# A change to a kernel

A Trainium2 kernel in raw Bass. Each change is traced through the code before it is run; then its result is given, and at the end why.

## The inputs

The reference program's inputs, by name, type and shape:

~~~text
x: float32 [30000, 128]
src: int32 [30000]
dst: int32 [30000]
node_vec1: float32 [30000, 1]
L0_gnn_W_fc: float32 [128, 128]
L0_gnn_gamma: float32 [128]
L0_gnn_beta: float32 [128]
L1_gnn_W1: float32 [256, 128]
L1_gnn_b1: float32 [128]
L1_gnn_W2: float32 [128, 1]
L1_gnn_b2: float32 [1]
L1_gnn_gamma: float32 [128]
L1_gnn_beta: float32 [128]
~~~

## The kernel

This version passes the check below. Parts that the changes do not touch are left out, as marked.

~~~python
from contextlib import ExitStack
import concourse.bass as bass
from concourse import mybir
F32 = mybir.dt.float32
BF16 = mybir.dt.bfloat16
I32 = mybir.dt.int32
ALU = mybir.AluOpType
ACT = mybir.ActivationFunctionType
P = 128
EPS = 1e-5
N_CONSTS = 12
BN_STEPS = 7
BANK_PAIR = [0, 2, 4, 6, 2]
ACT_NORM_FROM = 3
BIG = 1.6e38
PEELED = 2
ROWS = 125
TPC = 4
CHUNK = ROWS * TPC
ESLOTS = 3
NPART = 120
TPN = 5
NSLOTS = 5
def later(k, n):
    return not isinstance(k, int) or k >= n
def pipeline(eng, count, slots, *stages):
    def step(k, u, i):
        for lag, fn in stages:
            if later(k, lag) and (not isinstance(k, int) or k - lag < count):
                fn(k - lag, (u - lag) % slots, i + (u - lag) // slots)
    for k in range(PEELED * slots):
        step(k, k % slots, k // slots)
    with eng.Fori(PEELED, count // slots) as i:
        for u in range(slots):
            step(i * slots + u, u, i)
    for k in range(count, count + max(lag for lag, _ in stages)):
        step(k, k % slots, k // slots)
def loads_done(i):
    return 16 * (i + 1)
def gnn_two_layers(nc, x, src, dst, snorm, w_fc, gamma0, beta0, w1, b1, w2, b2, gamma1, beta1, out):
    N, D = x.shape
    E = src.shape[0]
    assert N == E and D == P and E % (CHUNK * ESLOTS) == 0
    EC = E // CHUNK
    ET = E // ROWS
    PER_PART = N // NPART
    NCH = PER_PART // TPN
    EROWS = E // NPART
    HALVES = EROWS // ROWS
    assert HALVES == 2 and NCH % NSLOTS == 0 and PER_PART * NPART == N
    keep_dram = nc.dram_tensor("keep_scratch", (E,), BF16, kind="Internal").ap()
    gate_dram = nc.dram_tensor("gate_scratch", (E,), BF16, kind="Internal").ap()
    hout_dram = nc.dram_tensor("hout_scratch", (N, D), F32, kind="Internal").ap()
    x1_dram = nc.dram_tensor("x1_scratch", (N, D), F32, kind="Internal").ap()
    agg_dram = nc.dram_tensor("agg_scratch", (N, D), F32, kind="Internal").ap()
    def node_chunk(table, c):
        return table.rearrange("(p j) f -> p j f", p=NPART)[:, bass.ds(c * TPN, TPN), :]
    with ExitStack() as ctx:
        def sb(name, shape, dt=F32):
            return ctx.enter_context(nc.sbuf_tensor(name, shape, dt))
        def sem(name):
            return ctx.enter_context(nc.semaphore(name))
        def sems(name, n):
            return [sem(f"{name}{i}") for i in range(n)]
        psum = ctx.enter_context(nc.psum_tensor("psum", [P, 8 * 512], F32))
        banks = [psum[:, 512 * i:512 * (i + 1)] for i in range(8)]
        CW = TPN * D
        node_table = sb("node_table", [P, NCH * CW])
        def node_cols(c):
            return node_table[:, bass.ds(c * CW, TPN * NPART)]
        def node_rows(c):
            return node_table[0:NPART, bass.ds(c * CW, CW)].rearrange("p (j f) -> p j f", f=D)
        def node_row(c, j):
            return node_table[0:NPART, bass.ds(c * CW + j * D, D)]
        ARENA = 16400
        arena = sb("arena", [P, ARENA])
        def carve(sizes):
            at, views = 0, []
            for n in sizes:
                views.append(arena[:, at:at + n])
                at += n
            assert at <= ARENA, at
            return views
        SRC, DST, END = range(3)
        idx_all = sb("idx_all", [P, EC + ESLOTS, 3, TPC], I32)
        idx_now = sb("idx_now", [P, ESLOTS, 3, TPC], I32)
        ident = sb("ident", [P, P])
# ... lines 88 to 96 left out
        g1_row = sb("g1_row", [NPART, D])
        be1_row = sb("be1_row", [NPART, D])
        snorm_sb = sb("snorm_sb", [NPART, PER_PART])
        A = carve([EROWS] * 9)
        src_i, dst_i, nxt_i, prv_i = (a[0:NPART].bitcast(I32) for a in A[0:4])
        src_f, dst_f, same_f, end_f = (a[0:NPART] for a in A[4:8])
        bf = A[8][0:NPART].bitcast(BF16)
        keep_b, gate_b = bf[:, 0:EROWS], bf[:, EROWS:2 * EROWS]
        ZER = max(TPN, TPC) * D
        V = carve([TPC * D] * 9 + [CHUNK] * 5 + [CHUNK + 1] * 3 + [CHUNK] * 9 + [CHUNK // 2] * 3 + [ZER])
        rows_s = [v.rearrange("p (t f) -> p t f", f=D) for v in V[0:3]]
        rows_d = [v.rearrange("p (t f) -> p t f", f=D) for v in V[3:6]]
        rows_y = [v.rearrange("p (t f) -> p t f", f=D) for v in V[6:9]]
# ... lines 110 to 112 left out
        den, num, y_t = V[19:22], V[22:25], V[25]
        hid, att_w = V[12], V[13]
        msg = V[17]
        aggT = V[19:22]
        gate_t = [v.bitcast(BF16) for v in V[26:29]]
        zeros = V[29]
        NV = carve([TPN * D] * (4 * NSLOTS) + [PER_PART * 6] + [PER_PART] * 6)
        relu_c, exp_c = ([v[:, 0:TPN * NPART] for v in NV[NSLOTS * i:NSLOTS * (i + 1)]] for i in (1, 2))
        nview = [v[0:NPART].rearrange("p (j f) -> p j f", f=D) for v in NV[0:4 * NSLOTS]]
        nx, nv, ne, no = (nview[NSLOTS * i:NSLOTS * (i + 1)] for i in range(4))
        st1 = NV[20][0:NPART].rearrange("p (j s) -> p j s", s=6)
        m_s, m_d, v_s, v_q, rstd1, mb1 = (v[0:NPART] for v in NV[21:27])
        st0 = sb("st0", [P, 2 * NCH, 6])
        st3 = sb("st3", [NPART, NSLOTS, TPN, 6])
        st2 = sb("st2", [NPART, NSLOTS, TPN, 6])
        mvA, mvB = (sb(n, [NPART, NSLOTS, TPN, 2]) for n in ("mvA", "mvB"))
# ... lines 129 to 139 left out
        gates_stored = sem("gates_stored")
        zeros_ready = sem("zeros_ready")
        hout_zeroed = sem("hout_zeroed")
        agg_zeroed = sem("agg_zeroed")
        block = ctx.enter_context(nc.Block())
        def edge_sems(n):
            return dict(
                gathered=sems(f"gathered{n}_", ESLOTS), gates=sems(f"gates{n}_", ESLOTS),
                scattered=sems(f"scattered{n}_", ESLOTS), staged=sem(f"staged{n}"),
                turned=sem(f"turned{n}"), copied=sem(f"copied{n}"), product=sem(f"product{n}"),
                zs_copied=sem(f"zs_copied{n}"), weight=sem(f"weight{n}"), y_turned=sem(f"y_turned{n}"),
                y_rows=sem(f"y_rows{n}"), y_ready=sem(f"y_ready{n}"), logit=sem(f"logit{n}"))
        L0, L1 = edge_sems(0), edge_sems(1)
        e_ready, carry_ready, gmax_ready, delta_ready = (sem(s) for s in ("e_ready", "carry_ready", "gmax_ready", "delta_ready"))
        act_step, exps_ready, w_ready, den_ready, num_ready = (sem(s) for s in ("act_step", "exps_ready", "w_ready", "den_ready", "num_ready"))
# ... lines 155 to 169 left out
        def _(sp):
            col = lambda v: v.rearrange("(p o) -> p o", o=1)
            loads = [(src_i, src.rearrange("(p j) -> p j", p=NPART)),
# ... lines 173 to 175 left out
                     (g0_col, col(gamma0)), (be0_col, col(beta0)),
                     (g1_row[:, :], gamma1.partition_broadcast(NPART)),
                     (be1_row[:, :], beta1.partition_broadcast(NPART)),
                     (snorm_sb[:, :], snorm.rearrange("(p j) o -> p (j o)", p=NPART))]
            assert len(loads) == N_CONSTS
            for to, fr in loads:
                sp.dma_start(to, fr).then_inc(consts, 16)
            sp.wait_ge(minus_one, 1)
            last = (NPART - 1) * EROWS
            sp.dma_start(nxt_i[0:NPART - 1, :], dst[1:last + 1].rearrange("(p j) -> p j", j=EROWS)).then_inc(shifted, 16)
            sp.dma_start(nxt_i[NPART - 1:NPART, 0:EROWS - 1], dst[last + 1:E].rearrange("(p j) -> p j", p=1)).then_inc(shifted, 16)
            sp.dma_start(prv_i[0:1, 1:EROWS], dst[0:EROWS - 1].rearrange("(p j) -> p j", p=1)).then_inc(shifted, 16)
            sp.dma_start(prv_i[1:NPART, :], dst[EROWS - 1:E - 1].rearrange("(p j) -> p j", j=EROWS)).then_inc(shifted, 16)
            sp.wait_ge(tables, 6)
            sp.dma_start(keep_dram.rearrange("(p j) -> p j", p=NPART), keep_b).then_inc(gates_stored, 16)
            sp.dma_start(gate_dram.rearrange("(p j) -> p j", p=NPART), gate_b).then_inc(gates_stored, 16)
            sp.wait_ge(gates_stored, 32)
            sp.wait_ge(zeros_ready, 1)
            def gate_load(L, table, used, zero=None):
                def step(k, u, i):
                    if later(k, ESLOTS):
                        sp.wait_ge(used, k - ESLOTS + 1)
                    sp.dma_start(gate_t[u][:, 0:CHUNK], table[bass.ds(k * CHUNK, CHUNK)].partition_broadcast(P)).then_inc(L["gates"][u], 16)
                    if zero is not None:
                        sp.dma_start(zero[bass.ds(k * CHUNK, CHUNK), :].rearrange("(p t) f -> p t f", t=TPN),
                                     zeros[0:CHUNK // TPN, 0:CW].rearrange("p (t f) -> p t f", f=D)).then_inc(agg_zeroed, 16)
                return step
            pipeline(sp, EC, ESLOTS, (0, gate_load(L0, gate_dram, gmax_ready, agg_dram)))
            for u in range(ESLOTS):
                sp.wait_ge(L0["scattered"][u], 16 * TPC * (EC // ESLOTS))
            def hout_load(c, u, i):
                if later(c, NSLOTS):
                    sp.wait_ge(scaled, c - NSLOTS + 1)
                sp.dma_start(nx[u], node_chunk(hout_dram, c)).then_inc(hout_loaded[u], 16)
            pipeline(sp, NCH, NSLOTS, (0, hout_load))
            def x_load(c, u, i):
# ... lines 212 to 216 left out
            with sp.Fori(0, NCH) as c:
                sp.wait_ge(norm_dve, c + 1)
                sp.wait_ge(norm_act, c + 1)
                sp.dma_start(node_chunk(x1_dram, c), node_rows(c)).then_inc(x1_stored, 16)
            pipeline(sp, EC, ESLOTS, (0, gate_load(L1, keep_dram, L1["y_ready"])))
            for u in range(ESLOTS):
                sp.wait_ge(L1["scattered"][u], 16 * TPC * (EC // ESLOTS))
            def agg_load(c, u, i):
                if later(c, NSLOTS):
                    sp.wait_ge(n2["normA"], c - NSLOTS + 1)
                sp.dma_start(nx[u], node_chunk(agg_dram, c)).then_inc(agg_loaded[u], 16)
# ... lines 228 to 234 left out
        def _(pool):
            pool.memset(nxt_i, -1)
            pool.memset(prv_i, -1).then_inc(minus_one, 1)
            pool.memset(zeros, 0.0).then_inc(zeros_ready, 1)
            pool.memset(ident[:, :], 0.0).then_inc(ident_zero, 1)
            pool.wait_ge(ident_zero, 1)
            pool.affine_select(out=ident[:, :], in_=ident[:, :], compare_op=ALU.not_equal, fill=1.0, base=0,
                               pattern=[[-1, P]], channel_multiplier=1).then_inc(ident_ready, 1)
            def gather(L, table, k, u, i):
                if later(k, ESLOTS):
                    pool.wait_ge(L["turned"], k - ESLOTS + 1)
                    pool.nop(nofuse=True)
                if later(k, 2 * ESLOTS):
                    pool.wait_ge(L["scattered"][u], (i - 1) * 16 * TPC)
                pool.tensor_copy(idx_now[0:ROWS, u, :, :],
                                 idx_all[0:ROWS, bass.ds(k, 1), :, :].rearrange("r o n t -> r (o n) t")).then_inc(L["staged"], 1)
                pool.wait_ge(L["staged"], k + 1)
                pool.nop(nofuse=True)
                for t in range(TPC):
                    for n, rows in ((SRC, rows_s), (DST, rows_d)):
                        pool.indirect_dma_start(
                            out=rows[u][0:ROWS, t, :], out_offset=None, in_=table,
                            in_offset=bass.IndirectOffsetOnAxis(ap=idx_now[0:ROWS, u, n, t:t + 1], axis=0),
                        ).then_inc(L["gathered"][u], 16)
            def scatter(L, table, k, u):
                pool.wait_ge(L["y_rows"], k + 1)
                pool.nop(nofuse=True)
                for t in range(TPC):
                    pool.indirect_dma_start(
                        out=table, out_offset=bass.IndirectOffsetOnAxis(ap=idx_now[0:ROWS, u, END, t:t + 1], axis=0),
                        in_=rows_y[u][0:ROWS, t, :], in_offset=None, bounds_check=N - 1, oob_is_err=False,
                    ).then_inc(L["scattered"][u], 16)
            def edge_pass(L, table, result, zeroed, chunks):
                for k in range(PEELED * ESLOTS):
                    gather(L, table, k, k % ESLOTS, k // ESLOTS)
                    if k == ESLOTS:
                        pool.wait_ge(zeroed, 16 * chunks)
                    if k >= ESLOTS:
                        scatter(L, result, k - ESLOTS, k % ESLOTS)
                with pool.Fori(PEELED, EC // ESLOTS) as i:
                    for u in range(ESLOTS):
                        gather(L, table, i * ESLOTS + u, u, i)
                        scatter(L, result, i * ESLOTS + u - ESLOTS, u)
                for u in range(ESLOTS):
                    pool.wait_ge(L["scattered"][u], (EC // ESLOTS - 1) * 16 * TPC)
                    pool.tensor_copy(idx_now[0:ROWS, u, END, :], idx_all[0:ROWS, EC + u, END, :]).then_inc(L["staged"], 1)
                    pool.wait_ge(L["staged"], EC + u + 1)
                    scatter(L, result, EC - ESLOTS + u, u)
            pool.wait_ge(idx_ready, 3)
            pool.wait_ge(gates_stored, 32)
            edge_pass(L0, x, hout_dram, hout_zeroed, NCH)
            pool.wait_ge(x1_stored, 16 * NCH)
            edge_pass(L1, x1_dram, agg_dram, agg_zeroed, EC)
            def add_rows(c, u, i):
                pool.wait_ge(agg_loaded[u], loads_done(i))
                pool.nop(nofuse=True)
                pool.tensor_tensor(nx[u], nx[u], node_rows(c), ALU.add).then_inc(n2["att"], 1)
                if later(c, NSLOTS):
                    pool.wait_ge(n2["mvB"], c - NSLOTS + 1)
                    pool.nop(nofuse=True)
                pool.tensor_tensor(ne[u], node_rows(c), be1_row[:, :].unsqueeze(1).to_broadcast([NPART, TPN, D]), ALU.add).then_inc(n2["xb"], 1)
            pipeline(pool, NCH, NSLOTS, (0, add_rows))
        @block.tensor
        def _(pe):
# ... lines 299 to 301 left out
            for n, tab in enumerate((src_f, dst_f, end_f)):
                for h in range(HALVES):
                    mm = pe.transpose(banks[n][0:ROWS, h * NPART:(h + 1) * NPART],
                                      tab[:, h * ROWS:(h + 1) * ROWS], ident[0:NPART, 0:NPART])
                mm.then_inc(idx_turned, 1)
            pe.transpose(banks[3][:, 0:P], w_fc_sb[:, :], ident[:, :]).then_inc(idx_turned, 1)
            def turn(L, k, u, i):
                pe.wait_ge(L["gathered"][u], (i + 1) * 32 * TPC)
                if later(k, 1):
                    pe.wait_ge(L["copied"], k)
                for bank, rows in ((0, rows_s), (1, rows_d)):
                    for t in range(TPC):
                        mm = pe.transpose(banks[bank][:, t * ROWS:(t + 1) * ROWS], rows[u][0:ROWS, t, :], ident[0:ROWS, 0:ROWS])
                mm.then_inc(L["turned"], 1)
            def turn_back(L, k, ys):
                pe.wait_ge(L["y_ready"], k + 1)
                if later(k, 1):
                    pe.wait_ge(L["y_rows"], k)
                for t in range(TPC):
                    mm = pe.transpose(banks[4][0:ROWS, t * D:(t + 1) * D], ys[:, t * ROWS:(t + 1) * ROWS], ident[:, :])
                mm.then_inc(L["y_turned"], 1)
            def step0(k, u, i):
                turn(L0, k, u, i)
                pe.wait_ge(L0["copied"], k + 1)
                if later(k, 1):
                    pe.wait_ge(L0["zs_copied"], k)
                    pe.wait_ge(e_ready, k)
                pe.matmul(banks[2][:, 0:CHUNK], w_fcT[:, :], xsT, start=True, stop=True)
                pe.matmul(banks[3][:, 0:CHUNK], w_fcT[:, :], xdT, start=True, stop=True).then_inc(L0["product"], 1)
                if later(k, 1):
                    turn_back(L0, k - 1, y_t)
            pe.wait_ge(idx_ready, 4)
            pipeline(pe, EC, ESLOTS, (0, step0))
            turn_back(L0, EC - 1, y_t)
            def turn_nodes(c, u, i):
                pe.wait_ge(scaled, c + 1)
                if later(c, 2):
                    pe.wait_ge(kept, c - 1)
                pair = BANK_PAIR[u]
                for j in range(TPN):
                    mm = pe.transpose(banks[pair + j // 3][:, (j % 3) * NPART:(j % 3 + 1) * NPART],
                                      nv[u][:, j, :], ident[0:NPART, 0:NPART])
                mm.then_inc(node_turned, 1)
            pe.wait_ge(L0["y_rows"], EC)
            pipeline(pe, NCH, NSLOTS, (0, turn_nodes))
            def turn_elu(c, u, i):
# ... lines 348 to 351 left out
                for j in range(TPN):
                    mm = pe.transpose(psum[0:NPART, pair * 512 + j * D:pair * 512 + (j + 1) * D],
                                      relu_c[u][:, j * NPART:(j + 1) * NPART], ident[:, :])
                mm.then_inc(elu_turned, 1)
            pipeline(pe, NCH, NSLOTS, (0, turn_elu))
            def step1(k, u, i):
                turn(L1, k, u, i)
                pe.wait_ge(L1["copied"], k + 1)
                if later(k, 1):
                    pe.wait_ge(L1["zs_copied"], k)
                pe.matmul(banks[2][:, 0:CHUNK], w1_sb[:, 0, :], xsT, start=True, stop=False)
                pe.matmul(banks[2][:, 0:CHUNK], w1_sb[:, 1, :], xdT, start=False, stop=True).then_inc(L1["product"], 1)
                if later(k, 1):
                    turn_back(L1, k - 1, aggT[(u - 1) % ESLOTS])
                pe.wait_ge(L1["zs_copied"], k + 1)
                if later(k, 1):
                    pe.wait_ge(L1["weight"], k)
                pe.matmul(banks[3][:, 0:CHUNK], w2_wide[:, :], hid, start=True, stop=True).then_inc(L1["logit"], 1)
            pe.wait_ge(s_ready, NCH)
            pipeline(pe, EC, ESLOTS, (0, step1))
            turn_back(L1, EC - 1, aggT[(EC - 1) % ESLOTS])
        @block.scalar
        def _(act):
            act.wait_ge(zeros_ready, 1)
            with act.Fori(0, NCH) as c:
                act.dma_start(node_chunk(hout_dram, c), zeros[0:NPART, 0:CW].rearrange("p (j f) -> p j f", f=D)).then_inc(hout_zeroed, 16)
            def copy_in(L, k, free, lag):
                act.wait_ge(L["turned"], k + 1)
                if later(k, lag):
                    act.wait_ge(free, k + 1 - lag)
                act.copy(xsT, banks[0][:, 0:CHUNK])
                act.copy(xdT, banks[1][:, 0:CHUNK]).then_inc(L["copied"], 1)
            def copy_rows(L, k, u, i):
                act.wait_ge(L["y_turned"], k + 1)
                if later(k, ESLOTS):
                    act.wait_ge(L["scattered"][u], i * 16 * TPC)
                act.copy(rows_y[u][0:ROWS], banks[4][0:ROWS, :].rearrange("p (t f) -> p t f", f=D)).then_inc(L["y_rows"], 1)
            def step0(k, u, i):
                copy_in(L0, k, L0["product"], 1)
                act.wait_ge(L0["product"], k + 1)
                if later(k, 1):
                    act.wait_ge(w_ready, k)
                act.copy(zsT, banks[2][:, 0:CHUNK]).then_inc(L0["zs_copied"], 1)
                if later(k, 1):
                    copy_rows(L0, k - 1, (u - 1) % ESLOTS, i if u else i - 1)
                act.wait_ge(delta_ready, k + 1)
                if later(k, 1):
                    act.wait_ge(num_ready, k)
                act.activation(c_t, delta, ACT.Relu).then_inc(act_step, 1)
                act.activation(ex_t, delta, ACT.Relu, scale=-1.0).then_inc(act_step, 1)
                act.wait_ge(act_step, 2 * k + 2)
                act.activation(c_t, c_t, ACT.Exp, scale=-1.0)
                act.activation(ex_t, ex_t, ACT.Exp, scale=-1.0).then_inc(exps_ready, 1)
            pipeline(act, EC, ESLOTS, (0, step0))
            copy_rows(L0, EC - 1, (EC - 1) % ESLOTS, EC // ESLOTS - 1)
            def keep_cols(c, u, i):
                act.wait_ge(node_turned, c + 1)
                pair = BANK_PAIR[u]
                act.copy(node_table[:, bass.ds(c * CW, 3 * NPART)], banks[pair][:, 0:3 * NPART])
                act.copy(node_table[:, bass.ds(c * CW + 3 * NPART, 2 * NPART)], banks[pair + 1][:, 0:2 * NPART]).then_inc(kept, 1)
            pipeline(act, NCH, NSLOTS, (0, keep_cols))
            act.wait_ge(bn_step, 1)
# ... lines 414 to 431 left out
            def step1(k, u, i):
                copy_in(L1, k, msg_ready, 1)
                act.wait_ge(L1["product"], k + 1)
                if later(k, 1):
                    act.wait_ge(L1["logit"], k)
                act.activation(hid, banks[2][:, 0:CHUNK], ACT.Relu, bias=b1_col).then_inc(L1["zs_copied"], 1)
                if later(k, 1):
                    copy_rows(L1, k - 1, (u - 1) % ESLOTS, i if u else i - 1)
                act.wait_ge(L1["logit"], k + 1)
                if later(k, 1):
                    act.wait_ge(msg_ready, k)
                act.activation(att_w, banks[3][:, 0:CHUNK], ACT.Sigmoid, bias=b2_col).then_inc(L1["weight"], 1)
            act.wait_ge(x1_stored, 16 * NCH)
            pipeline(act, EC, ESLOTS, (0, step1))
            copy_rows(L1, EC - 1, (EC - 1) % ESLOTS, EC // ESLOTS - 1)
            def root(mv, rs, ready, done):
                def stage(c, u, i):
                    act.wait_ge(ready, c + 1)
                    act.activation(rs[:, u, :], mv[:, u, :, 1:2].rearrange("p j o -> p (j o)"), ACT.Sqrt, bias=eps_n[:, :]).then_inc(done, 1)
                return stage
# ... lines 452 to 468 left out
        def _(dve):
# ... lines 470 to 488 left out
                last.then_inc(idx_ready, 1)
            dve.wait_ge(idx_turned, 4)
            dve.tensor_copy(w_fcT[:, :], banks[3][:, 0:P]).then_inc(idx_ready, 1)
            dve.wait_ge(gates_stored, 32)
            dve.wait_ge(idx_ready, 4)
            dve.memset(gmax[0][:, 0:1], -BIG).then_inc(carry_ready, 1)
            def step0(k, u, i):
                dve.wait_ge(L0["zs_copied"], k + 1)
                dve.tensor_tensor(e_t, banks[3][:, 0:CHUNK], zsT, ALU.mult).then_inc(e_ready, 1)
                prev = gmax[(u - 1) % ESLOTS]
                first = not later(k, 1)
                if not first:
                    dve.wait_ge(gmax_ready, k)
                    dve.tensor_copy(gmax[u][:, 0:1], prev[:, CHUNK:CHUNK + 1]).then_inc(carry_ready, 1)
                dve.wait_ge(e_ready, k + 1)
                dve.wait_ge(L0["gates"][u], loads_done(i))
                dve.tensor_tensor_scan(gmax[u][:, 1:CHUNK + 1], e_t, gate_t[u][:, 0:CHUNK],
                                       -BIG if first else prev[:, CHUNK:CHUNK + 1], ALU.max, ALU.min).then_inc(gmax_ready, 1)
                dve.wait_ge(carry_ready, k + 1)
                dve.wait_ge(gmax_ready, k + 1)
                dve.tensor_tensor(delta, e_t, gmax[u][:, 0:CHUNK], ALU.subtract).then_inc(delta_ready, 1)
                dve.wait_ge(exps_ready, k + 1)
                d, dp = den[u], den[(u - 1) % ESLOTS]
                q, qp = num[u], num[(u - 1) % ESLOTS]
                dve.tensor_tensor(e_t, ex_t, zsT, ALU.mult).then_inc(w_ready, 1)
                dve.tensor_tensor_scan(d, c_t, ex_t, 0.0 if first else dp[:, CHUNK - 1:CHUNK], ALU.mult, ALU.add).then_inc(den_ready, 1)
                dve.wait_ge(w_ready, k + 1)
                dve.tensor_tensor_scan(q, c_t, e_t, 0.0 if first else qp[:, CHUNK - 1:CHUNK], ALU.mult, ALU.add).then_inc(num_ready, 1)
                dve.wait_ge(den_ready, k + 1)
                dve.wait_ge(num_ready, k + 1)
                if later(k, 1):
                    dve.wait_ge(L0["y_turned"], k)
                dve.reciprocal(y_t, d).then_inc(rec_ready, 1)
                dve.wait_ge(rec_ready, k + 1)
                dve.tensor_tensor(y_t, q, y_t, ALU.mult).then_inc(L0["y_ready"], 1)
            pipeline(dve, EC, ESLOTS, (0, step0))
            HALF = TPN * NPART // 2
            def stats(c, u, i):
                dve.wait_ge(kept, c + 1)
                for h in range(2):
                    last = dve.bn_stats(st0[:, bass.ds(2 * c + h, 1), :].rearrange("p o s -> p (o s)"),
                                        node_table[:, bass.ds(c * CW + h * HALF, HALF)])
                last.then_inc(stats0, 1)
# ... lines 532 to 585 left out
            def step1(k, u, i):
                dve.wait_ge(L1["weight"], k + 1)
                if later(k, 1):
                    dve.wait_ge(L1["y_ready"], k)
                dve.tensor_tensor(msg, att_w, xsT, ALU.mult).then_inc(msg_ready, 1)
                dve.wait_ge(msg_ready, k + 1)
                dve.wait_ge(L1["gates"][u], loads_done(i))
                if later(k, ESLOTS):
                    dve.wait_ge(L1["y_turned"], k - ESLOTS + 1)
                dve.tensor_tensor_scan(aggT[u], gate_t[u][:, 0:CHUNK], msg,
                                       0.0 if not later(k, 1) else aggT[(u - 1) % ESLOTS][:, CHUNK - 1:CHUNK], ALU.mult, ALU.add).then_inc(L1["y_ready"], 1)
            pipeline(dve, EC, ESLOTS, (0, step1))
            def row_stats(rows, st, mv, c, u, st_sem, mv_sem):
                for j in range(TPN):
                    last = dve.bn_stats(st[:, u, j, :], rows[:, j, :])
# ... lines 601 to 610 left out
                def stage(c, u, i):
                    dve.wait_ge(sd_sem, c + 1)
                    dve.reciprocal(rs[:, u, :], rs[:, u, :]).then_inc(rs_sem, 1)
                    dve.wait_ge(rs_sem, c + 1)
                    dve.scalar_tensor_tensor(out=mb[:, u, :], in0=mv[:, u, :, 0:1].rearrange("p j o -> p (j o)"), scalar=-1.0,
                                             in1=rs[:, u, :], op0=ALU.mult, op1=ALU.mult).then_inc(mb_sem, 1)
# ... lines 617 to 627 left out
_INS = ["x", "src", "dst", "node_vec1", "L0_gnn_W_fc", "L0_gnn_gamma", "L0_gnn_beta", "L1_gnn_W1", "L1_gnn_b1",
        "L1_gnn_W2", "L1_gnn_b2", "L1_gnn_gamma", "L1_gnn_beta"]
def kernel(**inputs):
# ... lines 631 to 636 left out
    for name in _INS:
        a = _np.ascontiguousarray(inputs[name])
        arrays[f"in_{name}"] = a
        args.append(nc.dram_tensor(f"in_{name}", a.shape, _mybir.dt.from_np(a.dtype), kind="ExternalInput").ap())
    out = nc.dram_tensor("out_0", inputs["x"].shape, _mybir.dt.float32, kind="ExternalOutput").ap()
# ... lines 642 to 645 left out
~~~

## The check

Each version is built for the chip and then run in the instruction-level simulator with its race detector on. The run must end, and the outputs must be finite and agree with the reference within bounds. A version can fail by a data race, a semaphore race, a deadlock, NaN or inf, wrong values, a read of memory that it has not written, or a refusal by the build. The simulator fills memory that was never written with NaN and refuses most reads of bytes that still belong to an earlier tile.

## Change 1, to the kernel above

~~~diff
--- before.py
+++ after.py
@@ -10,6 +10,7 @@
 EPS = 1e-5
 N_CONSTS = 12
 BN_STEPS = 7
+X_PARTS = 5
 BANK_PAIR = [0, 2, 4, 6, 2]
 ACT_NORM_FROM = 3
 BIG = 1.6e38
@@ -20,6 +21,8 @@
 ESLOTS = 3
 NPART = 120
 TPN = 5
+WINDOW = 4
+WARM = 6
 NSLOTS = 5
 def later(k, n):
     return not isinstance(k, int) or k >= n
@@ -47,14 +50,17 @@
     NCH = PER_PART // TPN
     EROWS = E // NPART
     HALVES = EROWS // ROWS
+    assert PER_PART == HALVES * ROWS
     assert HALVES == 2 and NCH % NSLOTS == 0 and PER_PART * NPART == N
     keep_dram = nc.dram_tensor("keep_scratch", (E,), BF16, kind="Internal").ap()
     gate_dram = nc.dram_tensor("gate_scratch", (E,), BF16, kind="Internal").ap()
     hout_dram = nc.dram_tensor("hout_scratch", (N, D), F32, kind="Internal").ap()
     x1_dram = nc.dram_tensor("x1_scratch", (N, D), F32, kind="Internal").ap()
     agg_dram = nc.dram_tensor("agg_scratch", (N, D), F32, kind="Internal").ap()
+    rel_dram = nc.dram_tensor("rel_scratch", (E,), F32, kind="Internal").ap()
+    first_dram = nc.dram_tensor("first_scratch", (ET,), I32, kind="Internal").ap()
     def node_chunk(table, c):
-        return table.rearrange("(p j) f -> p j f", p=NPART)[:, bass.ds(c * TPN, TPN), :]
+        return table[bass.ds(c * TPN * NPART, TPN * NPART), :].rearrange("(j p) f -> p j f", p=NPART)
     with ExitStack() as ctx:
         def sb(name, shape, dt=F32):
             return ctx.enter_context(nc.sbuf_tensor(name, shape, dt))
@@ -72,7 +78,7 @@
             return node_table[0:NPART, bass.ds(c * CW, CW)].rearrange("p (j f) -> p j f", f=D)
         def node_row(c, j):
             return node_table[0:NPART, bass.ds(c * CW + j * D, D)]
-        ARENA = 16400
+        ARENA = 18100
         arena = sb("arena", [P, ARENA])
         def carve(sizes):
             at, views = 0, []
@@ -97,13 +103,23 @@
         g1_row = sb("g1_row", [NPART, D])
         be1_row = sb("be1_row", [NPART, D])
         snorm_sb = sb("snorm_sb", [NPART, PER_PART])
-        A = carve([EROWS] * 9)
+        first_row = sb("first_row", [1, ET], I32)
+        flag = sb("flag", [1, 1], I32)
+        flag_f = sb("flag_f", [1, 1])
+        win_i = sb("win_i", [NPART, WINDOW], I32)
+        win_f = sb("win_f", [NPART, WINDOW])
+        tcol = [sb(f"tcol{i}", [NPART, HALVES]) for i in range(7)]
+        tcol_i = [sb(f"tcol_i{i}", [NPART, HALVES], I32) for i in range(2)]
+        rel_max = sb("rel_max", [NPART, 1])
+        A = carve([EROWS] * 11)
+        snorm_in = A[10][0:ROWS, 0:HALVES * NPART].rearrange("p (h q) -> p h q", h=HALVES)
+        rel_f = A[9][0:NPART]
         src_i, dst_i, nxt_i, prv_i = (a[0:NPART].bitcast(I32) for a in A[0:4])
         src_f, dst_f, same_f, end_f = (a[0:NPART] for a in A[4:8])
         bf = A[8][0:NPART].bitcast(BF16)
         keep_b, gate_b = bf[:, 0:EROWS], bf[:, EROWS:2 * EROWS]
         ZER = max(TPN, TPC) * D
-        V = carve([TPC * D] * 9 + [CHUNK] * 5 + [CHUNK + 1] * 3 + [CHUNK] * 9 + [CHUNK // 2] * 3 + [ZER])
+        V = carve([TPC * D] * 9 + [CHUNK] * 5 + [CHUNK + 1] * 3 + [CHUNK] * 9 + [CHUNK // 2] * 3 + [ZER] + [CHUNK] * ESLOTS + [WINDOW * CHUNK])
         rows_s = [v.rearrange("p (t f) -> p t f", f=D) for v in V[0:3]]
         rows_d = [v.rearrange("p (t f) -> p t f", f=D) for v in V[3:6]]
         rows_y = [v.rearrange("p (t f) -> p t f", f=D) for v in V[6:9]]
@@ -116,13 +132,15 @@
         aggT = V[19:22]
         gate_t = [v.bitcast(BF16) for v in V[26:29]]
         zeros = V[29]
-        NV = carve([TPN * D] * (4 * NSLOTS) + [PER_PART * 6] + [PER_PART] * 6)
+        rel_t = [v[0:NPART] for v in V[30:33]]
+        onehot = V[33][0:NPART].rearrange("p (w e) -> p w e", w=WINDOW)
+        NV = carve([TPN * D] * (4 * NSLOTS) + [PER_PART * 6] + [PER_PART] * 6 + [2 * NCH * 6])
         relu_c, exp_c = ([v[:, 0:TPN * NPART] for v in NV[NSLOTS * i:NSLOTS * (i + 1)]] for i in (1, 2))
         nview = [v[0:NPART].rearrange("p (j f) -> p j f", f=D) for v in NV[0:4 * NSLOTS]]
         nx, nv, ne, no = (nview[NSLOTS * i:NSLOTS * (i + 1)] for i in range(4))
+        st0 = NV[27].rearrange("p (c s) -> p c s", s=6)
         st1 = NV[20][0:NPART].rearrange("p (j s) -> p j s", s=6)
         m_s, m_d, v_s, v_q, rstd1, mb1 = (v[0:NPART] for v in NV[21:27])
-        st0 = sb("st0", [P, 2 * NCH, 6])
         st3 = sb("st3", [NPART, NSLOTS, TPN, 6])
         st2 = sb("st2", [NPART, NSLOTS, TPN, 6])
         mvA, mvB = (sb(n, [NPART, NSLOTS, TPN, 2]) for n in ("mvA", "mvB"))
@@ -141,14 +159,32 @@
         zeros_ready = sem("zeros_ready")
         hout_zeroed = sem("hout_zeroed")
         agg_zeroed = sem("agg_zeroed")
+        first_step = sem("first_step")
+        rel_ready = sem("rel_ready")
+        first_stored = sem("first_stored")
+        first_ready = sem("first_ready")
+        max_turned = sem("max_turned")
+        flag_step = sem("flag_step")
+        win_ready = sem("win_ready")
+        snorm_ready = sem("snorm_ready")
+        x_resident = sem("x_resident")
         block = ctx.enter_context(nc.Block())
+        def by_width(eng, edge_pass):
+            is_narrow = eng.value_load(flag[0:1, 0:1], min_val=0, max_val=1)
+            with eng.If(is_narrow == 1):
+                edge_pass(True)
+            with eng.Else():
+                edge_pass(False)
+        def gathers_dst(L, k, narrow):
+            return not narrow or (L is L0 and isinstance(k, int) and k < WARM)
         def edge_sems(n):
             return dict(
                 gathered=sems(f"gathered{n}_", ESLOTS), gates=sems(f"gates{n}_", ESLOTS),
                 scattered=sems(f"scattered{n}_", ESLOTS), staged=sem(f"staged{n}"),
                 turned=sem(f"turned{n}"), copied=sem(f"copied{n}"), product=sem(f"product{n}"),
                 zs_copied=sem(f"zs_copied{n}"), weight=sem(f"weight{n}"), y_turned=sem(f"y_turned{n}"),
-                y_rows=sem(f"y_rows{n}"), y_ready=sem(f"y_ready{n}"), logit=sem(f"logit{n}"))
+                y_rows=sem(f"y_rows{n}"), y_ready=sem(f"y_ready{n}"), logit=sem(f"logit{n}"),
+                rel=sems(f"rel{n}_", ESLOTS), onehot=sem(f"onehot{n}"), expanded=sem(f"expanded{n}"), expanded_rows=sem(f"expanded_rows{n}"))
         L0, L1 = edge_sems(0), edge_sems(1)
         e_ready, carry_ready, gmax_ready, delta_ready = (sem(s) for s in ("e_ready", "carry_ready", "gmax_ready", "delta_ready"))
         act_step, exps_ready, w_ready, den_ready, num_ready = (sem(s) for s in ("act_step", "exps_ready", "w_ready", "den_ready", "num_ready"))
@@ -176,7 +212,7 @@
                      (g0_col, col(gamma0)), (be0_col, col(beta0)),
                      (g1_row[:, :], gamma1.partition_broadcast(NPART)),
                      (be1_row[:, :], beta1.partition_broadcast(NPART)),
-                     (snorm_sb[:, :], snorm.rearrange("(p j) o -> p (j o)", p=NPART))]
+                     (snorm_in[:, :, :], snorm.rearrange("(q h p) o -> q h (p o)", h=HALVES, p=NPART))]
             assert len(loads) == N_CONSTS
             for to, fr in loads:
                 sp.dma_start(to, fr).then_inc(consts, 16)
@@ -186,21 +222,37 @@
             sp.dma_start(nxt_i[NPART - 1:NPART, 0:EROWS - 1], dst[last + 1:E].rearrange("(p j) -> p j", p=1)).then_inc(shifted, 16)
             sp.dma_start(prv_i[0:1, 1:EROWS], dst[0:EROWS - 1].rearrange("(p j) -> p j", p=1)).then_inc(shifted, 16)
             sp.dma_start(prv_i[1:NPART, :], dst[EROWS - 1:E - 1].rearrange("(p j) -> p j", j=EROWS)).then_inc(shifted, 16)
+            for c in range(X_PARTS):
+                w = PER_PART // X_PARTS
+                sp.dma_start(node_table[0:NPART, c * w * D:(c + 1) * w * D].rearrange("p (t f) -> p t f", f=D),
+                             x[c * w * NPART:(c + 1) * w * NPART, :].rearrange("(t p) f -> p t f", p=NPART)).then_inc(x_resident, 16)
             sp.wait_ge(tables, 6)
             sp.dma_start(keep_dram.rearrange("(p j) -> p j", p=NPART), keep_b).then_inc(gates_stored, 16)
             sp.dma_start(gate_dram.rearrange("(p j) -> p j", p=NPART), gate_b).then_inc(gates_stored, 16)
-            sp.wait_ge(gates_stored, 32)
+            sp.wait_ge(rel_ready, 2)
+            sp.dma_start(rel_dram.rearrange("(p j) -> p j", p=NPART), rel_f).then_inc(gates_stored, 16)
+            sp.dma_start(first_dram.rearrange("(q h) -> q h", h=HALVES), tcol_i[1][:, :]).then_inc(first_stored, 16)
+            sp.wait_ge(first_stored, 16)
+            sp.dma_start(first_row[:, :], first_dram.rearrange("(o t) -> o t", o=1)).then_inc(first_ready, 16)
+            sp.wait_ge(gates_stored, 48)
             sp.wait_ge(zeros_ready, 1)
-            def gate_load(L, table, used, zero=None):
+            def gate_load(L, table, used, zero, narrow):
                 def step(k, u, i):
                     if later(k, ESLOTS):
                         sp.wait_ge(used, k - ESLOTS + 1)
+                        sp.nop(nofuse=True)
                     sp.dma_start(gate_t[u][:, 0:CHUNK], table[bass.ds(k * CHUNK, CHUNK)].partition_broadcast(P)).then_inc(L["gates"][u], 16)
+                    if narrow:
+                        if later(k, ESLOTS):
+                            sp.wait_ge(L["onehot"], k - ESLOTS + 1)
+                            sp.nop(nofuse=True)
+                        sp.dma_start(rel_t[u], rel_dram[bass.ds(k * CHUNK, CHUNK)].partition_broadcast(NPART)).then_inc(L["rel"][u], 16)
                     if zero is not None:
                         sp.dma_start(zero[bass.ds(k * CHUNK, CHUNK), :].rearrange("(p t) f -> p t f", t=TPN),
                                      zeros[0:CHUNK // TPN, 0:CW].rearrange("p (t f) -> p t f", f=D)).then_inc(agg_zeroed, 16)
                 return step
-            pipeline(sp, EC, ESLOTS, (0, gate_load(L0, gate_dram, gmax_ready, agg_dram)))
+            sp.wait_ge(flag_step, 2)
+            by_width(sp, lambda narrow: pipeline(sp, EC, ESLOTS, (0, gate_load(L0, gate_dram, gmax_ready, agg_dram, narrow))))
             for u in range(ESLOTS):
                 sp.wait_ge(L0["scattered"][u], 16 * TPC * (EC // ESLOTS))
             def hout_load(c, u, i):
@@ -218,7 +270,7 @@
                 sp.wait_ge(norm_dve, c + 1)
                 sp.wait_ge(norm_act, c + 1)
                 sp.dma_start(node_chunk(x1_dram, c), node_rows(c)).then_inc(x1_stored, 16)
-            pipeline(sp, EC, ESLOTS, (0, gate_load(L1, keep_dram, L1["y_ready"])))
+            by_width(sp, lambda narrow: pipeline(sp, EC, ESLOTS, (0, gate_load(L1, keep_dram, L1["y_ready"], None, narrow))))
             for u in range(ESLOTS):
                 sp.wait_ge(L1["scattered"][u], 16 * TPC * (EC // ESLOTS))
             def agg_load(c, u, i):
@@ -240,7 +292,8 @@
             pool.wait_ge(ident_zero, 1)
             pool.affine_select(out=ident[:, :], in_=ident[:, :], compare_op=ALU.not_equal, fill=1.0, base=0,
                                pattern=[[-1, P]], channel_multiplier=1).then_inc(ident_ready, 1)
-            def gather(L, table, k, u, i):
+            pool.iota(win_i[:, :], pattern=[[NPART, WINDOW]], base=0, channel_multiplier=1).then_inc(win_ready, 1)
+            def gather(L, table, k, u, i, narrow):
                 if later(k, ESLOTS):
                     pool.wait_ge(L["turned"], k - ESLOTS + 1)
                     pool.nop(nofuse=True)
@@ -250,8 +303,9 @@
                                  idx_all[0:ROWS, bass.ds(k, 1), :, :].rearrange("r o n t -> r (o n) t")).then_inc(L["staged"], 1)
                 pool.wait_ge(L["staged"], k + 1)
                 pool.nop(nofuse=True)
+                ends = [(SRC, rows_s)] + [(DST, rows_d)] * gathers_dst(L, k, narrow)
                 for t in range(TPC):
-                    for n, rows in ((SRC, rows_s), (DST, rows_d)):
+                    for n, rows in ends:
                         pool.indirect_dma_start(
                             out=rows[u][0:ROWS, t, :], out_offset=None, in_=table,
                             in_offset=bass.IndirectOffsetOnAxis(ap=idx_now[0:ROWS, u, n, t:t + 1], axis=0),
@@ -264,16 +318,16 @@
                         out=table, out_offset=bass.IndirectOffsetOnAxis(ap=idx_now[0:ROWS, u, END, t:t + 1], axis=0),
                         in_=rows_y[u][0:ROWS, t, :], in_offset=None, bounds_check=N - 1, oob_is_err=False,
                     ).then_inc(L["scattered"][u], 16)
-            def edge_pass(L, table, result, zeroed, chunks):
+            def edge_pass(L, table, result, zeroed, chunks, narrow):
                 for k in range(PEELED * ESLOTS):
-                    gather(L, table, k, k % ESLOTS, k // ESLOTS)
+                    gather(L, table, k, k % ESLOTS, k // ESLOTS, narrow)
                     if k == ESLOTS:
                         pool.wait_ge(zeroed, 16 * chunks)
                     if k >= ESLOTS:
                         scatter(L, result, k - ESLOTS, k % ESLOTS)
                 with pool.Fori(PEELED, EC // ESLOTS) as i:
                     for u in range(ESLOTS):
-                        gather(L, table, i * ESLOTS + u, u, i)
+                        gather(L, table, i * ESLOTS + u, u, i, narrow)
                         scatter(L, result, i * ESLOTS + u - ESLOTS, u)
                 for u in range(ESLOTS):
                     pool.wait_ge(L["scattered"][u], (EC // ESLOTS - 1) * 16 * TPC)
@@ -281,10 +335,12 @@
                     pool.wait_ge(L["staged"], EC + u + 1)
                     scatter(L, result, EC - ESLOTS + u, u)
             pool.wait_ge(idx_ready, 3)
-            pool.wait_ge(gates_stored, 32)
-            edge_pass(L0, x, hout_dram, hout_zeroed, NCH)
+            pool.wait_ge(gates_stored, 48)
+            pool.wait_ge(max_turned, 2)
+            pool.wait_ge(flag_step, 2)
+            by_width(pool, lambda narrow: edge_pass(L0, x, hout_dram, hout_zeroed, NCH, narrow))
             pool.wait_ge(x1_stored, 16 * NCH)
-            edge_pass(L1, x1_dram, agg_dram, agg_zeroed, EC)
+            by_width(pool, lambda narrow: edge_pass(L1, x1_dram, agg_dram, agg_zeroed, EC, narrow))
             def add_rows(c, u, i):
                 pool.wait_ge(agg_loaded[u], loads_done(i))
                 pool.nop(nofuse=True)
@@ -305,8 +361,36 @@
                                       tab[:, h * ROWS:(h + 1) * ROWS], ident[0:NPART, 0:NPART])
                 mm.then_inc(idx_turned, 1)
             pe.transpose(banks[3][:, 0:P], w_fc_sb[:, :], ident[:, :]).then_inc(idx_turned, 1)
-            def turn(L, k, u, i):
-                pe.wait_ge(L["gathered"][u], (i + 1) * 32 * TPC)
+            pe.wait_ge(rel_ready, 3)
+            pe.transpose(banks[4][0:1, 0:NPART], rel_max[:, :], ident[0:NPART, 0:NPART]).then_inc(max_turned, 1)
+            for h in range(HALVES):
+                mm = pe.transpose(banks[5][0:NPART, h * ROWS:(h + 1) * ROWS], snorm_in[:, h, :], ident[0:ROWS, 0:ROWS])
+            mm.then_inc(max_turned, 1)
+            def expand(L, narrow):
+                def stage(k, u, i):
+                    if gathers_dst(L, k, narrow):
+                        if narrow:
+                            if k == WARM - 1:
+                                pe.wait_ge(x_resident, 16 * X_PARTS)
+                            pe.nop(nofuse=True).then_inc(L["expanded"], 1)
+                        return
+                    pe.wait_ge(L["onehot"], k + 1)
+                    if later(k, 1):
+                        pe.wait_ge(L["expanded_rows"], k)
+                    for t in range(TPC):
+                        first = pe.value_load(first_row[0:1, bass.ds(k * TPC + t, 1)], min_val=0, max_val=PER_PART - WINDOW)
+                        for w in range(WINDOW):
+                            mm = pe.matmul(banks[5][0:ROWS, t * D:(t + 1) * D], onehot[:, w, t * ROWS:(t + 1) * ROWS],
+                                           node_table[0:NPART, bass.ds((first + w) * D, D)], start=(w == 0), stop=(w == WINDOW - 1))
+                    mm.then_inc(L["expanded"], 1)
+                return stage
+            def turn(L, k, u, i, narrow):
+                if gathers_dst(L, k, narrow):
+                    pe.wait_ge(L["gathered"][u], (i + 1) * 32 * TPC)
+                else:
+                    warm = WARM // ESLOTS if L is L0 else 0
+                    pe.wait_ge(L["gathered"][u], (i + 1 + warm) * 16 * TPC)
+                    pe.wait_ge(L["expanded_rows"], k + 1)
                 if later(k, 1):
                     pe.wait_ge(L["copied"], k)
                 for bank, rows in ((0, rows_s), (1, rows_d)):
@@ -320,8 +404,8 @@
                 for t in range(TPC):
                     mm = pe.transpose(banks[4][0:ROWS, t * D:(t + 1) * D], ys[:, t * ROWS:(t + 1) * ROWS], ident[:, :])
                 mm.then_inc(L["y_turned"], 1)
-            def step0(k, u, i):
-                turn(L0, k, u, i)
+            def step0(k, u, i, narrow):
+                turn(L0, k, u, i, narrow)
                 pe.wait_ge(L0["copied"], k + 1)
                 if later(k, 1):
                     pe.wait_ge(L0["zs_copied"], k)
@@ -331,8 +415,11 @@
                 if later(k, 1):
                     turn_back(L0, k - 1, y_t)
             pe.wait_ge(idx_ready, 4)
-            pipeline(pe, EC, ESLOTS, (0, step0))
-            turn_back(L0, EC - 1, y_t)
+            def edge_pass0(narrow):
+                pipeline(pe, EC, ESLOTS, (0, expand(L0, narrow)), (1, lambda k, u, i: step0(k, u, i, narrow)))
+                turn_back(L0, EC - 1, y_t)
+            pe.wait_ge(flag_step, 2)
+            by_width(pe, edge_pass0)
             def turn_nodes(c, u, i):
                 pe.wait_ge(scaled, c + 1)
                 if later(c, 2):
@@ -354,8 +441,8 @@
                                       relu_c[u][:, j * NPART:(j + 1) * NPART], ident[:, :])
                 mm.then_inc(elu_turned, 1)
             pipeline(pe, NCH, NSLOTS, (0, turn_elu))
-            def step1(k, u, i):
-                turn(L1, k, u, i)
+            def step1(k, u, i, narrow):
+                turn(L1, k, u, i, narrow)
                 pe.wait_ge(L1["copied"], k + 1)
                 if later(k, 1):
                     pe.wait_ge(L1["zs_copied"], k)
@@ -368,13 +455,27 @@
                     pe.wait_ge(L1["weight"], k)
                 pe.matmul(banks[3][:, 0:CHUNK], w2_wide[:, :], hid, start=True, stop=True).then_inc(L1["logit"], 1)
             pe.wait_ge(s_ready, NCH)
-            pipeline(pe, EC, ESLOTS, (0, step1))
-            turn_back(L1, EC - 1, aggT[(EC - 1) % ESLOTS])
+            def edge_pass1(narrow):
+                pipeline(pe, EC, ESLOTS, (0, expand(L1, narrow)), (1, lambda k, u, i: step1(k, u, i, narrow)))
+                turn_back(L1, EC - 1, aggT[(EC - 1) % ESLOTS])
+            by_width(pe, edge_pass1)
         @block.scalar
         def _(act):
             act.wait_ge(zeros_ready, 1)
             with act.Fori(0, NCH) as c:
                 act.dma_start(node_chunk(hout_dram, c), zeros[0:NPART, 0:CW].rearrange("p (j f) -> p j f", f=D)).then_inc(hout_zeroed, 16)
+            def copy_expanded(L, narrow):
+                def stage(k, u, i):
+                    if not narrow:
+                        return
+                    if gathers_dst(L, k, narrow):
+                        act.nop(nofuse=True).then_inc(L["expanded_rows"], 1)
+                        return
+                    act.wait_ge(L["expanded"], k + 1)
+                    if later(k, ESLOTS):
+                        act.wait_ge(L["turned"], k - ESLOTS + 1)
+                    act.copy(rows_d[u][0:ROWS], banks[5][0:ROWS, :].rearrange("p (t f) -> p t f", f=D)).then_inc(L["expanded_rows"], 1)
+                return stage
             def copy_in(L, k, free, lag):
                 act.wait_ge(L["turned"], k + 1)
                 if later(k, lag):
@@ -402,8 +503,12 @@
                 act.wait_ge(act_step, 2 * k + 2)
                 act.activation(c_t, c_t, ACT.Exp, scale=-1.0)
                 act.activation(ex_t, ex_t, ACT.Exp, scale=-1.0).then_inc(exps_ready, 1)
-            pipeline(act, EC, ESLOTS, (0, step0))
-            copy_rows(L0, EC - 1, (EC - 1) % ESLOTS, EC // ESLOTS - 1)
+            def edge_pass0(narrow):
+                pipeline(act, EC, ESLOTS, (0, copy_expanded(L0, narrow)), (1, step0))
+                copy_rows(L0, EC - 1, (EC - 1) % ESLOTS, EC // ESLOTS - 1)
+            act.wait_ge(flag_step, 2)
+            by_width(act, edge_pass0)
+            act.wait_ge(x_resident, 16 * X_PARTS)
             def keep_cols(c, u, i):
                 act.wait_ge(node_turned, c + 1)
                 pair = BANK_PAIR[u]
@@ -442,8 +547,10 @@
                     act.wait_ge(msg_ready, k)
                 act.activation(att_w, banks[3][:, 0:CHUNK], ACT.Sigmoid, bias=b2_col).then_inc(L1["weight"], 1)
             act.wait_ge(x1_stored, 16 * NCH)
-            pipeline(act, EC, ESLOTS, (0, step1))
-            copy_rows(L1, EC - 1, (EC - 1) % ESLOTS, EC // ESLOTS - 1)
+            def edge_pass1(narrow):
+                pipeline(act, EC, ESLOTS, (0, copy_expanded(L1, narrow)), (1, step1))
+                copy_rows(L1, EC - 1, (EC - 1) % ESLOTS, EC // ESLOTS - 1)
+            by_width(act, edge_pass1)
             def root(mv, rs, ready, done):
                 def stage(c, u, i):
                     act.wait_ge(ready, c + 1)
@@ -489,9 +596,54 @@
                 last.then_inc(idx_ready, 1)
             dve.wait_ge(idx_turned, 4)
             dve.tensor_copy(w_fcT[:, :], banks[3][:, 0:P]).then_inc(idx_ready, 1)
-            dve.wait_ge(gates_stored, 32)
+            d0 = dst_f[:, 0:EROWS:ROWS]
+            quot, quot_f, rest, low, high, first_f, first_node = (t[:, :] for t in tcol)
+            def link(ins, n):
+                ins.then_inc(first_step, 1)
+                dve.wait_ge(first_step, n)
+            link(dve.tensor_scalar(quot, d0, 1.0 / NPART, 0.5 / NPART - 0.5, ALU.mult, ALU.add), 1)
+            link(dve.tensor_copy(tcol_i[0][:, :], quot), 2)
+            link(dve.tensor_copy(quot_f, tcol_i[0][:, :]), 3)
+            link(dve.scalar_tensor_tensor(out=rest, in0=quot_f, scalar=-float(NPART), in1=d0, op0=ALU.mult, op1=ALU.add), 4)
+            link(dve.tensor_scalar(low, rest, 0.0, None, ALU.is_lt), 5)
+            link(dve.tensor_scalar(high, rest, float(NPART), None, ALU.is_ge), 6)
+            link(dve.tensor_tensor(first_f, quot_f, low, ALU.subtract), 7)
+            link(dve.tensor_tensor(first_f, first_f, high, ALU.add), 8)
+            link(dve.tensor_scalar(first_f, first_f, float(PER_PART - WINDOW), None, ALU.min), 9)
+            dve.tensor_copy(tcol_i[1][:, :], first_f).then_inc(rel_ready, 1)
+            link(dve.tensor_scalar(first_node, first_f, float(NPART), None, ALU.mult), 10)
+            dve.tensor_tensor(rel_f.rearrange("p (h r) -> p h r", h=HALVES), dst_f.rearrange("p (h r) -> p h r", h=HALVES),
+                              first_node.unsqueeze(2).to_broadcast([NPART, HALVES, ROWS]), ALU.subtract).then_inc(rel_ready, 1)
+            dve.wait_ge(rel_ready, 2)
+            dve.tensor_reduce(rel_max[:, :], rel_f, mybir.AxisListType.X, ALU.max).then_inc(rel_ready, 1)
+            dve.wait_ge(win_ready, 1)
+            dve.tensor_copy(win_f[:, :], win_i[:, :]).then_inc(rel_ready, 1)
+            dve.wait_ge(max_turned, 1)
+            dve.tensor_reduce(flag_f[:, :], banks[4][0:1, 0:NPART], mybir.AxisListType.X, ALU.max).then_inc(flag_step, 1)
+            dve.wait_ge(flag_step, 1)
+            dve.tensor_scalar(flag[:, :], flag_f[:, :], float(WINDOW * NPART), None, ALU.is_lt).then_inc(flag_step, 1)
+            dve.wait_ge(max_turned, 2)
+            dve.tensor_copy(snorm_sb[:, :].rearrange("p (q h) -> p h q", h=HALVES),
+                            banks[5][0:NPART, 0:PER_PART].rearrange("p (h q) -> p h q", h=HALVES)).then_inc(snorm_ready, 1)
+            dve.wait_ge(rel_ready, 4)
+            dve.wait_ge(snorm_ready, 1)
+            dve.wait_ge(flag_step, 2)
+            dve.wait_ge(gates_stored, 48)
             dve.wait_ge(idx_ready, 4)
             dve.memset(gmax[0][:, 0:1], -BIG).then_inc(carry_ready, 1)
+            def make_onehot(L, narrow):
+                def stage(k, u, i):
+                    if not narrow:
+                        return
+                    dve.wait_ge(L["rel"][u], loads_done(i))
+                    if gathers_dst(L, k, narrow):
+                        dve.nop(nofuse=True).then_inc(L["onehot"], 1)
+                        return
+                    if later(k, 1):
+                        dve.wait_ge(L["expanded"], k)
+                    dve.tensor_tensor(onehot, rel_t[u].unsqueeze(1).to_broadcast([NPART, WINDOW, CHUNK]),
+                                      win_f[:, :].unsqueeze(2).to_broadcast([NPART, WINDOW, CHUNK]), ALU.is_equal).then_inc(L["onehot"], 1)
+                return stage
             def step0(k, u, i):
                 dve.wait_ge(L0["zs_copied"], k + 1)
                 dve.tensor_tensor(e_t, banks[3][:, 0:CHUNK], zsT, ALU.mult).then_inc(e_ready, 1)
@@ -521,7 +673,7 @@
                 dve.reciprocal(y_t, d).then_inc(rec_ready, 1)
                 dve.wait_ge(rec_ready, k + 1)
                 dve.tensor_tensor(y_t, q, y_t, ALU.mult).then_inc(L0["y_ready"], 1)
-            pipeline(dve, EC, ESLOTS, (0, step0))
+            by_width(dve, lambda narrow: pipeline(dve, EC, ESLOTS, (0, make_onehot(L0, narrow)), (1, step0)))
             HALF = TPN * NPART // 2
             def stats(c, u, i):
                 dve.wait_ge(kept, c + 1)
@@ -594,7 +746,7 @@
                     dve.wait_ge(L1["y_turned"], k - ESLOTS + 1)
                 dve.tensor_tensor_scan(aggT[u], gate_t[u][:, 0:CHUNK], msg,
                                        0.0 if not later(k, 1) else aggT[(u - 1) % ESLOTS][:, CHUNK - 1:CHUNK], ALU.mult, ALU.add).then_inc(L1["y_ready"], 1)
-            pipeline(dve, EC, ESLOTS, (0, step1))
+            by_width(dve, lambda narrow: pipeline(dve, EC, ESLOTS, (0, make_onehot(L1, narrow)), (1, step1)))
             def row_stats(rows, st, mv, c, u, st_sem, mv_sem):
                 for j in range(TPN):
                     last = dve.bn_stats(st[:, u, j, :], rows[:, j, :])
~~~

### Trace

1. The hunks in order.
   - Constants X_PARTS=5, WINDOW=4, WARM=6; new assert PER_PART == HALVES*ROWS.
   - DRAM scratch rel_dram and first_dram; node_chunk maps nodes as (j p).
   - ARENA 18100; new SBUF first_row, flag, win, tcol and rel_max; A gains rel_f and snorm_in.
   - V gains rel_t and onehot; st0 moves into NV[27].
   - New semaphores first_step, rel_ready, first_stored, first_ready, max_turned, flag_step, win_ready, snorm_ready, x_resident, rel, onehot, expanded, expanded_rows.
   - by_width branches on flag.
   - SP: snorm layout, x into node_table, rel and first tables stored, first_row loaded, rel_t loads.
   - Pool: iota, optional DST gathers.
   - PE: transposes into banks 4 and 5, expand into bank 5, turn with new waits, lagged pipelines.
   - ACT: copy_expanded, x_resident wait.
   - DVE: first/rel/flag computation, make_onehot.

2. Sizes. PER_PART=250, so N=E=30000, EC=60, ET=240, NCH=50. The V sum is 4608+2500+1503+4500+750+640+1500+2000 = 18001, under 18100. The NV sum is 12800+1500+1500+600 = 16400. A is 2750. In SBUF, node_table takes 128000 B and the arena 72400 B, 200400 together. The other visible tensors add: idx_all 3024, idx_now 144, ident 512, the two row constants 1024, snorm_sb 1000, first_row 960, st2+st3 1200, mvA+mvB 400, and the small new ones about 120. That gives about 208784 B, against the about 208 KiB the Trainium skill states as usable. Lines 88 to 96, holding the weights, are left out, so the full total cannot be formed. Four weight matrices of about 2.5 KB would leave it under the limit, tightly.

3. Arena aliasing. Do rel_f (2250–2500) and snorm_in (2500–2750) get overwritten too early by rows_d (1536–3072)? The pool waits `gates_stored, 48` and `max_turned, 2` before gathering. Those cover the store of rel_f, the reduce (through PE's `rel_ready, 3`), and both snorm transposes. st0 at 15800–16400 meets rel_t[2] and onehot. Layer 1's rel loads are issued after SP's loop has waited `norm_dve, c + 1` and `norm_act, c + 1` up to 50, and DVE waits for those loads before it writes onehot. Layer 0's expand finishes before node_turned lets the node phase run. Those lines close it.

4. The new layout. x lands as node t*120+p at partition p, column t. In layer 1, node_rows(c) holds node c*600+j*120+p at column 5c+j, which matches the new node_chunk. snorm as (q h p) gives t=2q+h, and the copy to "p (q h)" restores that order. The layout is consistent.

5. Lagged pipeline. Trip i=2, u=0 calls stage 1 with a register k equal to 5, where gathers_dst returns False. Is the gathered count wrong there? Its i is 2+(-1)//3=1, so the wait is (1+1+2)*64=256; slot 2 received 128 from chunk 2 and 128 from chunk 5, also 256. Chunk 8 asks (2+1+2)*64=320=256+64. expanded_rows ≥ 6 comes from the six ACT nops. The tail k=60 calls stage 1 with 59, u=2, i=19: (19+1+2)*64=1408 = 256+18*64. In layer 1, warm=0 and each chunk adds 64. The counts agree.

6. Deadlock. make_onehot(k) needs expanded ≥ k, meaning expand(k-1), which PE issues before step(k-2). expand(k) needs onehot(k), which DVE issues after step(k-2). copy_expanded(k) needs expand(k) and turned ≥ k-2. step(k-1) on PE, ACT and DVE all follow. SP's rel load for k waits onehot ≥ k-2, which is earlier work. No cycle appears.

7. Buffers in the expand path.
   - onehot: rewritten only after `expanded` reaches k.
   - Bank 5: refilled after `expanded_rows` reaches k. DVE's snorm copy precedes snorm_ready, which DVE waits before any onehot.
   - rows_d[0], chunk 6: ACT waits turned ≥ 4, so chunk 3 has been transposed.
   - rel_t: reloaded after onehot.
   - node_table, layer 0: `pe.wait_ge(x_resident, 16 * X_PARTS)` at k=5, before the first matmuls at k=6.
   - node_table, layer 1: onehot waits rel[0], whose DMA SP issues after all norms.
   - Each bank-5 group runs start on w=0 to stop on w=3 before the next column range opens.

8. Setup chain on DVE. Each link waits its own first_step count. rel_f reads first_node after count 10. rel_ready rises 1 to 4 from DVE alone, and the Trainium skill calls that engine strict FIFO. first is clamped to 246, so first+w ends at 249. flag_f is read after `flag_step, 1`, and every engine waits `flag_step, 2` before its first load of flag.

9. first_row. Who orders its write before its read? The write is `sp.dma_start(first_row[:, :], first_dram.rearrange(...)).then_inc(first_ready, 16)`. The read is `pe.value_load(first_row[0:1, bass.ds(k * TPC + t, 1)], ...)` in expand. A search of the printed engines for a wait on first_ready finds none: the name occurs at its creation and in that increment. Left-out lines are untouched by the change, so they cannot wait on a semaphore it creates.

10. Is there an indirect order? Before its first expand, PE waits rel_ready 3, idx_ready 4, flag_step 2, x_resident 80, onehot ≥ 7 and expanded_rows ≥ 6. rel_ready, idx_ready and flag_step come from DVE work and x_resident from other DMAs. onehot descends from the rel_t loads, issued by SP after the first_row load on the same queue. SP waits `first_stored, 16` before that load, then `gates_stored, 48`; neither is the load's own completion. The Trainium skill says completion is not FIFO per issuing engine and that only the DMA's completion semaphore shows its data has landed. A [1, 240] row and a 120-partition load can use different engines. So the later rel load may not order the read.

11. Is the read reached? It sits in the narrow branch, taken when the largest dst offset in a tile from its first window is below 480. Thirty thousand sorted destinations over as many nodes span on average about 125 nodes per 125-edge tile, plus at most 119 where the first window is not clamped, so the branch is expected. In time the row lands long before chunk 6, so values would normally be right; the defect is the missing wait.

12. Weighing. Layout, counts, aliasing and slot reuse close. The unordered pair is the SP DMA write of first_row and PE's register load of it, present on every narrow run. The space total is the lesser risk. The forecast is a data race on first_row, which would go unreported only if the detector takes same-queue DMAs as ordered or ignores register loads.

Verdict before the run: it fails with a data race (chance of passing: 12 in 100).

### Result

The version failed with a semaphore race.

~~~text
SemaphoreRace: The program ends on core 0 but no engine of the core is ordered after these semaphore increments. Wait for each on core 0 before the program ends (a plain Pool drain also waits for Pool's own DMAs):
  semaphore $116 first_ready: SP (I-81) (incremented it to 16)
~~~

## Trying a fix

Steps 9 and 10 found this fault. The message's `$116 first_ready` is SP's increment to 16 from the `first_row` load, which no engine waits on. PE must take that wait before `expand`; placed ahead of `by_width(pe, edge_pass0)`, it covers both branches and both layers.

~~~diff
--- before.py
+++ after.py
@@ -420,4 +420,5 @@
                 turn_back(L0, EC - 1, y_t)
             pe.wait_ge(flag_step, 2)
+            pe.wait_ge(first_ready, 16)
             by_width(pe, edge_pass0)
             def turn_nodes(c, u, i):
~~~

One DMA raises `first_ready` to exactly 16, so PE's wait is met once and orders every `value_load` of `first_row` after the landed row. SP reaches that load through `rel_ready` and `first_stored`, neither of which needs PE's edge pass, so no cycle arises. No space is added. The remaining risk is a second fault in the branches that the first report hid. Chance of passing: 84 in 100.

The patched version passed the check.

The run confirms that the wait on `first_ready` removes the report and that nothing else stops the check; the patched version was not run on a chip. The patch cures the fault. It gives up only a start of PE's edge pass before the row has landed, in the wide branch too. By the code, SP could instead wait before its first gate loads, which reach PE through DVE's waits; that was not run.

## Why change 1 failed

The rule is in the message: a DMA's increment that no engine is ordered after when the program ends is an error in itself. The kernel before the change had neither `first_row` nor its load.

The harm on a chip is unclear. By the Trainium skill's DMA page, the 128-partition `gate_t` loads behind the row spread over 16 engines, each incrementing after its earlier writes. DVE's wait on them probably covers the row before chunk 6, by an accident of load shapes.

The trace in hindsight. Step 9 found the missing wait. Step 12 then weighed the memory pair and the space total, and forecast a data race. It did not ask what the check says of an increment that no wait follows, although the check lists "a semaphore race" separately.

Step 10 is incomplete. Of the loads that SP issues after the `first_row` load it followed only the `rel_t` loads, and step 12 then called the pair unordered. It overlooked the `gate_t[u]` loads in the same SP step. DVE's step0 for chunk 0 waits `dve.wait_ge(L0["gates"][u], loads_done(i))`, before the one-hot of chunk 6. Calling the pair unordered was therefore probably too strong for the chip.

Step 2's tight space total was not a fault: the patched version has the same allocations and builds.

To carry over. When a change adds a semaphore to a DMA, pair its increment with a wait; if there is none and no engine of the core is ordered after the increment in another way (for one of Pool's own DMAs a plain Pool drain, which the message also accepts), expect this checker to report the increment itself as unordered at program end, even where other waits may happen to protect the data.
